# A change to a kernel

A Trainium2 kernel in raw Bass for eight cores. Each change is traced through the code before it is run; then its result is given, and at the end why.

## The inputs

From the reference program:

~~~python
kernel_name = 'mk_rec_standalone_d1_rec_r8_da559a'
_drawn_inputs = setup_inputs
def setup_inputs(seed: int=0):
    np.random.seed(seed)
    _w = jnp.asarray
    def _rec_inputs():
        import jax
        import jax.numpy as jnp
        _rk = jax.random.key(seed)
        r_target_item = -9.80646e-05 + 1.00041 * jax.random.normal(jax.random.fold_in(_rk, 1), (2048, 128), jnp.float32)
        r_history_sequence = -9.97791e-05 + 0.999858 * jax.random.normal(jax.random.fold_in(_rk, 2), (2048, 200, 128), jnp.float32)
        r_mask = jax.random.randint(jax.random.fold_in(_rk, 3), (2048, 200), 0, 2, jnp.int32)
        return (r_target_item, r_history_sequence, r_mask)
    r_target_item, r_history_sequence, r_mask = _rec_inputs()
    def _L0_rec_setup():
        import jax, jax.numpy as jnp
        import numpy as np
        NUM_HEADS = 4
        HEAD_DIM = 32
        SCALE = HEAD_DIM ** 0.5
        key = jax.random.key(seed)
        ks = jax.random.split(key, 7)
        B, L, D = (512, 200, 128)
        return {'target_item': jax.random.normal(ks[0], (B, D), dtype=jnp.float32), 'history_sequence': jax.random.normal(ks[1], (B, L, D), dtype=jnp.float32), 'mask': jax.random.randint(ks[2], (B, L), 0, 2, dtype=jnp.int32), 'W_q': jax.random.normal(ks[3], (D, D), dtype=jnp.float32) * 0.05, 'W_k': jax.random.normal(ks[4], (D, D), dtype=jnp.float32) * 0.05, 'W_v': jax.random.normal(ks[5], (D, D), dtype=jnp.float32) * 0.05, 'W_o': jax.random.normal(ks[6], (D, D), dtype=jnp.float32) * 0.05}
    _L0_rec_all = _L0_rec_setup()
    _L0_rec_in = {k: v for k, v in _L0_rec_all.items() if k in ('W_q', 'W_k', 'W_v', 'W_o')}
    del _L0_rec_all
    return {'r_target_item': r_target_item, 'r_history_sequence': r_history_sequence, 'r_mask': r_mask, 'L0_rec_W_q': _L0_rec_in['W_q'], 'L0_rec_W_k': _L0_rec_in['W_k'], 'L0_rec_W_v': _L0_rec_in['W_v'], 'L0_rec_W_o': _L0_rec_in['W_o']}
def setup_inputs(seed=0):
    import zlib
    import numpy as np
    out = dict(_drawn_inputs(seed))
    spreads = {}
    factors = {}
    for name, (base, spread) in spreads.items():
        noise = np.random.default_rng([zlib.crc32(name.encode()), seed]).standard_normal(out[name].shape)
        drawn = base * np.exp(spread * noise) if base else spread * noise
        out[name] = jnp.asarray(drawn.astype(out[name].dtype))
    for name, factor in factors.items():
        out[name] = (out[name] * factor).astype(out[name].dtype)
    return out
~~~

## The kernel

This version passes the check below.

~~~python
from contextlib import ExitStack
import concourse.bass as bass
from concourse import mybir
P = 128
TILES = 4
A = 4
PAIR = 2
J = 16
QUAD = P // A
GROUP = TILES * A * PAIR
LOADS = [(0, 4), (4, 8), (8, 11), (11, 13)]
NEG = -3.0e38
FLOOR = -1.0e37
def target_attention(nc, consts, hist, hist_end, mask, yT):
    F32 = mybir.dt.float32
    BF16 = mybir.dt.bfloat16
    I32 = mybir.dt.int32
    ALU = mybir.AluOpType
    ACT = mybir.ActivationFunctionType
    AX = mybir.AxisListType
    D, B = yT.shape
    L = mask.shape[1]
    FULL = L // J
    T = FULL + 1
    END = L - FULL * J
    HD = QUAD
    H = D // HD
    NB = D // HD
    M = A * H * PAIR
    HB = H * PAIR
    S = T * QUAD
    GROUPS = B // GROUP
    CG = P // GROUP
    CHUNKS = B // P
    XBUFS = 4
    SCALE = HD ** 0.5
    STEP = P * TILES * D
    assert END * 2 == J and M == QUAD and GROUPS % XBUFS == 0
    WHOLE = GROUPS - 1
    UNITS = [(g, 0, T) for g in range(WHOLE)] + [(GROUPS - 1, 0, 8), (GROUPS - 1, 8, T)]
    A1, B1 = WHOLE, WHOLE + 1
    TURNED = [LOADS] * WHOLE + [[(0, 2), (2, 4), (4, 8), (8, 11), (11, T)]]
    PAIRED = 0
    WARM_UPS = 4
    VISITED = {0: [3, 4], 1: [5, 6]}
    NU = len(UNITS)
    PARTS = [[u for u in range(NU) if UNITS[u][0] == g] for g in range(GROUPS)]
    JOINED = [g for g in range(GROUPS) if len(PARTS[g]) > 1]
    def steps(u):
        return UNITS[u][1:]
    def last_of(u):
        g = UNITS[u][0]
        return g if u == PARTS[g][-1] else None
    def turned_until(g, t):
        return sum(len(TURNED[i]) for i in range(g)) + sum(t0 < t for t0, _ in TURNED[g])
    COPIES = [(tile, a) for tile in range(TILES) for a in range(A)]
    def act_copies(u):
        return {A1: COPIES[0:6], B1: COPIES[0:5]}.get(u, COPIES[0:8])
    def dve_copies(u):
        return {A1: COPIES[6:9], B1: COPIES[5:10]}.get(u, [])
    def pool_copies(u):
        return {A1: COPIES[9:16], B1: COPIES[10:16]}.get(u, COPIES[8:16])
    ctx = ExitStack()
    with ctx:
        def sb(name, shape, dt=F32):
            return ctx.enter_context(nc.sbuf_tensor(name, shape, dt))
        def bank(name):
            return ctx.enter_context(nc.psum_tensor(name, [P, 512], F32))
        def sem(name):
            return ctx.enter_context(nc.semaphore(name))
        x = [sb(f"x{k}", [P, T, TILES, D]) for k in range(XBUFS)]
        xT = [sb(f"xT{k}", [P, T, TILES, NB, QUAD]) for k in range(2)]
        keys = [sb(f"keys{c}", [P, NB, CG * TILES, A, H, PAIR]) for c in range(CHUNKS)]
        probs = [sb(f"probs{k}", [P, T, QUAD]) for k in range(2)]
        probsT = [sb(f"probsT{k}", [P, T, A, HB]) for k in range(2)]
        weights = [sb(f"weights{k}", [P, T, TILES, A, HB]) for k in range(2)]
        negmax = sb("negmax", [P, NU])
        total = sb("total", [P, NU])
        inverse = sb("inverse", [P, GROUPS])
        group_negmax = sb("group_negmax", [P, GROUPS])
        rescale = sb("rescale", [P, NU])
        rescaled = sb("rescaled", [P, NU])
        group_total = sb("group_total", [P, GROUPS])
        factor = sb("factor", [P, NU])
        ctx_part = [sb(f"ctx_part{n}", [P, D]) for n in range(len(JOINED))]
        ctx_rows = [sb(f"ctx_rows{k}", [P, 2, D]) for k in range(2)]
        ctxT = sb("ctxT", [P, GROUPS, TILES * A, H, PAIR])
        y_out = sb("y_out", [P, B])
        mask_in = sb("mask_in", [P, CHUNKS, L], I32)
        masked = [sb(f"masked{c}", [P, T, PAIR, J], BF16) for c in range(CHUNKS)]
        picks = sb("picks", [P, CG * TILES, A, H, PAIR], BF16)
        wrong_half = sb("wrong_half", [P, PAIR])
        ident = sb("ident", [P, P])
        zeros = sb("zeros", [P, 256], BF16)
        tgtT = [sb(f"tgtT{c}", [P, A, CG * TILES, PAIR]) for c in range(CHUNKS)]
        outW = sb("outW", [P, H, D])
        borrowed = x[XBUFS - 1]
        wq, wk, wv, wo = (borrowed[:, 0, i, :] for i in range(4))
        tgt, woT = borrowed[:, 1, 0:CHUNKS, :], borrowed[:, 1, CHUNKS, :]
        packed = borrowed[:, 0:2].rearrange("p t s d -> p (t s d)")[:, 0:(4 + CHUNKS) * D]
        scoreW, *uT = (borrowed[:, i].rearrange("p s d -> p (s d)") for i in range(2, 3 + CHUNKS))
        ps_scores = [bank(f"ps_scores{k}") for k in range(2)]
        ps_ctx = [bank(f"ps_ctx{k}") for k in range(4)]
        ps_trans = bank("ps_trans")
        ps_y = bank("ps_y")
        ps_product, ps_u = ps_ctx, [ps_y, ps_scores[1]]
        x_loaded = [[sem(f"x_loaded{k}_{i}") for i in range(len(LOADS))] for k in range(XBUFS)]
        consts_loaded = sem("consts_loaded")
        mask_loaded = sem("mask_loaded")
        ident_zeroed = sem("ident_zeroed")
        ident_ready = sem("ident_ready")
        picks_zeroed = sem("picks_zeroed")
        picks_ready = sem("picks_ready")
        x_end_zeroed = sem("x_end_zeroed")
        masked_set = sem("masked_set")
        weights_zeroed = sem("weights_zeroed")
        keys_zeroed = sem("keys_zeroed")
        zeros_ready = sem("zeros_ready")
        floor_set = sem("floor_set")
        wrong_half_ready = sem("wrong_half_ready")
        score_product_ready = sem("score_product_ready")
        scoreW_ready = sem("scoreW_ready")
        woT_ready = sem("woT_ready")
        woT_copied = sem("woT_copied")
        out_product_ready = sem("out_product_ready")
        outW_ready = sem("outW_ready")
        tgtT_ready = sem("tgtT_ready")
        tgtT_copied = sem("tgtT_copied")
        u_ready = sem("u_ready")
        uT_ready = sem("uT_ready")
        keys_ready = sem("keys_ready")
        masked_ready = [sem(f"masked_ready{c}") for c in range(CHUNKS)]
        xT_ready = sem("xT_ready")
        scores_ready = sem("scores_ready")
        negmax_ready = sem("negmax_ready")
        exp_ready = sem("exp_ready")
        probsT_ready = sem("probsT_ready")
        inverse_ready = sem("inverse_ready")
        weights_by_act = sem("weights_by_act")
        weights_by_pool = sem("weights_by_pool")
        weights_by_dve = sem("weights_by_dve")
        ctx_ready = sem("ctx_ready")
        joint_step = sem("joint_step")
        group_negmax_ready = sem("group_negmax_ready")
        rescale_ready = sem("rescale_ready")
        factor_ready = sem("factor_ready")
        part_scaled = sem("part_scaled")
        ctx_by_act = sem("ctx_by_act")
        ctx_by_dve = sem("ctx_by_dve")
        ctxT_ready = sem("ctxT_ready")
        ctxT_copied = sem("ctxT_copied")
        y_ready = sem("y_ready")
        y_copied = sem("y_copied")
        y_stored = sem("y_stored")
        def make_masked(engine, c):
            for b2 in range(PAIR):
                engine.tensor_scalar(masked[c][:, 0:FULL, b2, :],
                                     mask_in[:, c, 0:FULL * J].rearrange("p (t j) -> p t j", j=J), 0.0,
                                     wrong_half[:, b2:b2 + 1], ALU.is_equal, ALU.max)
                last = engine.tensor_scalar(masked[c][:, FULL, b2, 0:J:2], mask_in[:, c, FULL * J:L], 0.0,
                                            wrong_half[:, b2:b2 + 1], ALU.is_equal, ALU.max)
            return last
        def ctx_bank(u):
            return ps_ctx[u % 4][:, 0:D]
        def score_columns(u):
            t0, t1 = steps(u)
            return slice(S - (t1 - t0) * QUAD, S)
        def wait_ctx_rows(engine, g):
            if g in JOINED:
                engine.wait_ge(ctx_by_dve, JOINED.index(g) + 1)
            else:
                engine.wait_ge(ctx_by_act, g + 1)
        PROJECTED = [(0, 3), (3, GROUPS)]
        STORED_EARLY = PROJECTED[-1][0] * GROUP
        block = ctx.enter_context(nc.Block())
        @block.sync
        def _(sp):
            def load(g, i):
                k, (t0, t1) = g % XBUFS, LOADS[i]
                whole = min(t1, FULL)
                rows = hist[g][t0 * STEP:whole * STEP].rearrange("(p f) -> p f", p=P)
                sp.dma_start(x[k][:, t0:whole].rearrange("p t s d -> p (t s d)"), rows).then_inc(x_loaded[k][i], 16)
                if t1 == T:
                    if g < XBUFS:
                        sp.wait_ge(x_end_zeroed, k + 1)
                    sp.dma_start(x[k][0:P:2, FULL], hist_end[g]).then_inc(x_loaded[k][i], 16)
            sp.dma_start(packed, consts).then_inc(consts_loaded, 16)
            load(0, 0)
            sp.dma_start(mask_in[:], mask.rearrange("(c p) l -> p c l", p=P)).then_inc(mask_loaded, 16)
            for i in range(1, len(LOADS)):
                load(0, i)
            for g in range(1, GROUPS):
                if g == XBUFS - 1:
                    sp.wait_ge(scores_ready, 1)
                    sp.wait_ge(outW_ready, 1)
                    sp.wait_ge(keys_ready, CG + 1)
                if g >= XBUFS:
                    sp.wait_ge(ctx_ready, PARTS[g - XBUFS][-1] + 1)
                for i in range(len(LOADS)):
                    load(g, i)
            sp.wait_ge(y_copied, len(PROJECTED) - 1)
            sp.dma_start(yT[:, 0:STORED_EARLY], y_out[:, 0:STORED_EARLY]).then_inc(y_stored, 16)
            sp.wait_ge(y_copied, len(PROJECTED))
            sp.dma_start(yT[:, STORED_EARLY:B], y_out[:, STORED_EARLY:B]).then_inc(y_stored, 16)
            sp.wait_ge(y_stored, 32)
        @block.gpsimd
        def _(pool):
            nc.gpsimd.memset(ident[:], 0.0).then_inc(ident_zeroed, 1)
            pool.wait_ge(ident_zeroed, 1)
            nc.gpsimd.affine_select(out=ident[:], in_=ident[:], compare_op=ALU.not_equal, fill=1.0, base=0,
                                    pattern=[[-1, P]], channel_multiplier=1).then_inc(ident_ready, 1)
            nc.gpsimd.memset(picks[:], 0.0).then_inc(picks_zeroed, 1)
            nc.gpsimd.memset(x[0][:, FULL], 0.0).then_inc(x_end_zeroed, 1)
            for c in range(CHUNKS):
                nc.gpsimd.memset(masked[c][:], 1.0).then_inc(masked_set, 1)
            pool.wait_ge(picks_zeroed, 1)
            for b2 in range(PAIR):
                view = picks[:, :, :, :, b2]
                nc.gpsimd.affine_select(out=view, in_=view, compare_op=ALU.not_equal, fill=NEG, base=-b2,
                                        pattern=[[-A * PAIR, CG * TILES], [-PAIR, A], [0, H]],
                                        channel_multiplier=1).then_inc(picks_ready, 1)
            for k in range(1, XBUFS):
                nc.gpsimd.memset(x[k][:, FULL], 0.0).then_inc(x_end_zeroed, 1)
            nc.gpsimd.memset(weights[1][:], 0.0).then_inc(weights_zeroed, 1)
            for c in range(1, CHUNKS):
                nc.gpsimd.memset(keys[c][:], 0.0).then_inc(keys_zeroed, 1)
            pool.wait_ge(mask_loaded, 16)
            pool.wait_ge(masked_set, CHUNKS)
            pool.wait_ge(wrong_half_ready, PAIR)
            make_masked(nc.gpsimd, 1).then_inc(masked_ready[1], 1)
            pool.wait_ge(weights_zeroed, 2)
            pool.wait_ge(masked_ready[1], 1)
            for u in range(NU):
                pool.wait_ge(probsT_ready, u + 1)
                if u >= 2:
                    pool.wait_ge(ctx_ready, u - 1)
                t0, t1 = steps(u)
                for tile, a in pool_copies(u):
                    last = nc.gpsimd.tensor_copy(weights[u % 2][QUAD * a:QUAD * (a + 1), t0:t1, tile, a, :],
                                                 probsT[u % 2][QUAD * tile:QUAD * (tile + 1), t0:t1, a, :])
                last.then_inc(weights_by_pool, 1)
        @block.vector
        def _(dve):
            def transpose_rows(g, t0, t1):
                k = g % XBUFS
                load = sum(end <= t0 for _, end in LOADS)
                dve.wait_ge(x_loaded[k][load], (g // XBUFS + 1) * (32 if t1 == T else 16))
                if t0 == 0 and g >= 2:
                    dve.wait_ge(scores_ready, PARTS[g - 2][-1] + 1)
                nc.vector.transpose(xT[g % 2][:, t0:t1].rearrange("p t s b j -> p (t s b j)"),
                                    x[k][:, t0:t1].rearrange("p t s d -> p (t s d)")).then_inc(xT_ready, 1)
            def take_max(u):
                dve.wait_ge(scores_ready, u + 1)
                nc.vector.reduce_max(negmax[:, u:u + 1], ps_scores[u % 2][:, score_columns(u).start:S + 1], AX.X,
                                     negate=True).then_inc(negmax_ready, 1)
            def transpose_probs(u):
                t0, t1 = steps(u)
                dve.wait_ge(exp_ready, u + 1)
                if u >= 2:
                    dve.wait_ge(weights_by_act, u - 1)
                    dve.wait_ge(weights_by_pool, u - 1)
                nc.vector.transpose(probsT[u % 2][:, t0:t1].rearrange("p t a m -> p (t a m)"),
                                    probs[u % 2][:, t0:t1].rearrange("p t j -> p (t j)")).then_inc(probsT_ready, 1)
                g = last_of(u)
                if g is not None and g not in JOINED:
                    nc.vector.reciprocal(inverse[:, g:g + 1], total[:, u:u + 1]).then_inc(inverse_ready, 1)
            def copy_weights(u):
                t0, t1 = steps(u)
                dve.wait_ge(probsT_ready, u + 1)
                dve.wait_ge(ctx_ready, u - 1)
                for tile, a in dve_copies(u):
                    last = nc.vector.tensor_copy(weights[u % 2][QUAD * a:QUAD * (a + 1), t0:t1, tile, a, :],
                                                 probsT[u % 2][QUAD * tile:QUAD * (tile + 1), t0:t1, a, :])
                last.then_inc(weights_by_dve, 1)
            def joint_max(g):
                parts = slice(PARTS[g][0], PARTS[g][-1] + 1)
                dve.wait_ge(negmax_ready, PARTS[g][-1] + 1)
                nc.vector.tensor_reduce(group_negmax[:, g:g + 1], negmax[:, parts], AX.X,
                                        ALU.min).then_inc(group_negmax_ready, 1)
            def joint_factors(g, step):
                n = JOINED.index(g)
                parts = slice(PARTS[g][0], PARTS[g][-1] + 1)
                if step == 0:
                    dve.wait_ge(rescale_ready, n + 1)
                    dve.wait_ge(exp_ready, PARTS[g][-1] + 1)
                    nc.vector.tensor_tensor(rescaled[:, parts], rescale[:, parts], total[:, parts],
                                            ALU.mult).then_inc(joint_step, 1)
                if step == 1:
                    dve.wait_ge(joint_step, 3 * n + 1)
                    nc.vector.reduce_sum(group_total[:, g:g + 1], rescaled[:, parts], AX.X).then_inc(joint_step, 1)
                if step == 2:
                    dve.wait_ge(joint_step, 3 * n + 2)
                    nc.vector.reciprocal(inverse[:, g:g + 1], group_total[:, g:g + 1]).then_inc(joint_step, 1)
                if step == 3:
                    dve.wait_ge(joint_step, 3 * n + 3)
                    nc.vector.tensor_scalar(factor[:, parts], rescale[:, parts], inverse[:, g:g + 1], None,
                                            ALU.mult).then_inc(factor_ready, 1)
            def join_parts(g):
                n = JOINED.index(g)
                acc = ctx_part[n]
                done = sum(len(PARTS[i]) - 1 for i in JOINED[:n])
                dve.wait_ge(part_scaled, done + 1)
                if g >= 2:
                    dve.wait_ge(ctxT_ready, g - 1)
                for u in PARTS[g][1:]:
                    dve.wait_ge(ctx_ready, u + 1)
                    last = u == PARTS[g][-1]
                    if u != PARTS[g][1]:
                        dve.wait_ge(part_scaled, done + u - PARTS[g][0])
                    op = nc.vector.scalar_tensor_tensor(ctx_rows[g % 2][:, 0, :] if last else acc[:], ctx_bank(u),
                                                        factor[:, u:u + 1], acc[:], ALU.mult, ALU.add)
                    op.then_inc(ctx_by_dve if last else part_scaled, 1)
            def transpose_u(c):
                dve.wait_ge(u_ready, c + 1)
                nc.vector.transpose(uT[c], ps_u[c][:]).then_inc(uT_ready, 1)
            def set_floor(k):
                nc.vector.memset(ps_scores[k][:, S:S + 1], FLOOR).then_inc(floor_set, 1)
            nc.vector.memset(zeros[:], 0.0).then_inc(zeros_ready, 1)
            nc.vector.memset(keys[0][:], 0.0).then_inc(keys_zeroed, 1)
            nc.vector.memset(weights[0][:], 0.0).then_inc(weights_zeroed, 1)
            set_floor(0)
            dve.wait_ge(ident_ready, 1)
            for b2 in range(PAIR):
                nc.vector.reduce_sum(wrong_half[:, b2:b2 + 1], ident[:, 1 - b2:P:PAIR],
                                     AX.X).then_inc(wrong_half_ready, 1)
            first, second, *rest = TURNED[0]
            transpose_rows(0, *first)
            transpose_u(0)
            transpose_u(1)
            dve.wait_ge(uT_ready, 2)
            set_floor(1)
            dve.wait_ge(mask_loaded, 16)
            dve.wait_ge(masked_set, 1)
            dve.wait_ge(wrong_half_ready, PAIR)
            make_masked(nc.vector, 0).then_inc(masked_ready[0], 1)
            for t0, t1 in (second, *rest):
                transpose_rows(0, t0, t1)
            for g in range(1, WHOLE - 1):
                first, second, third, fourth = TURNED[g]
                transpose_rows(g, *first)
                transpose_rows(g, *second)
                take_max(g - 1)
                transpose_rows(g, *third)
                transpose_probs(g - 1)
                transpose_rows(g, *fourth)
            G2, G1 = GROUPS - 2, GROUPS - 1
            first, second, third, fourth = TURNED[G2]
            transpose_rows(G2, *first)
            take_max(G2 - 1)
            transpose_rows(G2, *second)
            transpose_probs(G2 - 1)
            transpose_rows(G2, *third)
            transpose_rows(G2, *fourth)
            first, second, third, fourth, fifth = TURNED[G1]
            transpose_rows(G1, *first)
            take_max(G2)
            transpose_rows(G1, *second)
            transpose_probs(G2)
            transpose_rows(G1, *third)
            transpose_rows(G1, *fourth)
            take_max(A1)
            transpose_rows(G1, *fifth)
            transpose_probs(A1)
            take_max(B1)
            copy_weights(A1)
            joint_max(G1)
            transpose_probs(B1)
            copy_weights(B1)
            for step in range(4):
                joint_factors(G1, step)
            join_parts(G1)
        @block.scalar
        def _(act):
            def exponential(u):
                t0, t1 = steps(u)
                act.wait_ge(negmax_ready, u + 1)
                if u >= 2:
                    act.wait_ge(probsT_ready, u - 1)
                nc.scalar.activation(probs[u % 2][:, t0:t1].rearrange("p t j -> p (t j)"),
                                     ps_scores[u % 2][:, score_columns(u)], ACT.Exp, bias=negmax[:, u:u + 1],
                                     accum_out=total[:, u:u + 1]).then_inc(exp_ready, 1)
            def copy_weights(u, first=0, end=None):
                copies = act_copies(u)
                end = len(copies) if end is None else end
                if first == 0:
                    act.wait_ge(probsT_ready, u + 1)
                    if u < 2:
                        act.wait_ge(weights_zeroed, 2)
                    else:
                        act.wait_ge(ctx_ready, u - 1)
                t0, t1 = steps(u)
                for tile, a in copies[first:end]:
                    last = nc.scalar.copy(weights[u % 2][QUAD * a:QUAD * (a + 1), t0:t1, tile, a, :],
                                          probsT[u % 2][QUAD * tile:QUAD * (tile + 1), t0:t1, a, :])
                if end == len(copies):
                    last.then_inc(weights_by_act, 1)
            def rescale_parts(g):
                parts = slice(PARTS[g][0], PARTS[g][-1] + 1)
                act.wait_ge(group_negmax_ready, JOINED.index(g) + 1)
                nc.scalar.activation(rescale[:, parts], negmax[:, parts], ACT.Exp, bias=group_negmax[:, g:g + 1],
                                     scale=-1.0).then_inc(rescale_ready, 1)
            def scale_first_part(g):
                u, n = PARTS[g][0], JOINED.index(g)
                act.wait_ge(ctx_ready, u + 1)
                act.wait_ge(factor_ready, n + 1)
                nc.scalar.activation(ctx_part[n][:], ctx_bank(u), ACT.Copy,
                                     scale=factor[:, u:u + 1]).then_inc(part_scaled, 1)
            def normalize_ctx(g):
                u = PARTS[g][0]
                act.wait_ge(ctx_ready, u + 1)
                act.wait_ge(inverse_ready, g + 1)
                if g >= 2:
                    act.wait_ge(ctxT_ready, g - 1)
                if u < PAIRED:
                    nc.scalar.activation(ctx_rows[g % 2][:].rearrange("p s d -> p (s d)"), ps_ctx[u % 4][:, 0:2 * D],
                                         ACT.Copy, scale=inverse[:, g:g + 1]).then_inc(ctx_by_act, 1)
                else:
                    nc.scalar.activation(ctx_rows[g % 2][:, 0, :], ctx_bank(u), ACT.Copy,
                                         scale=inverse[:, g:g + 1]).then_inc(ctx_by_act, 1)
            def copy_ctxT(g):
                act.wait_ge(ctxT_ready, g + 1)
                if g < PAIRED:
                    for side in range(2):
                        rows = ps_trans[:, P * side:P * (side + 1)].rearrange("p (k e m) -> p k e m", k=2, e=2)
                        last = nc.scalar.copy(ctxT[:, g].rearrange("p (k e a) h b -> p k e (a h b)", k=2, e=2)[:, :, side],
                                              rows[:, :, side])
                else:
                    last = nc.scalar.copy(ctxT[:, g].rearrange("p n h b -> p (n h b)"), ps_trans[:, 0:P])
                last.then_inc(ctxT_copied, 1)
            def copy_y(n):
                cols = slice(GROUP * PROJECTED[n][0], GROUP * PROJECTED[n][1])
                act.wait_ge(y_ready, n + 1)
                nc.scalar.copy(y_out[:, cols], ps_y[:, cols]).then_inc(y_copied, 1)
            def copy_targetT(c):
                act.wait_ge(tgtT_ready, 1)
                nc.scalar.copy(tgtT[c][:], ps_trans[:, P * c:P * (c + 1)].rearrange(
                    "p (n a b) -> p a n b", a=A, b=PAIR)).then_inc(tgtT_copied, 1)
            def place_keys(c, groups):
                rows_of = range(groups[0] * TILES, (groups[-1] + 1) * TILES)
                n0, n1 = rows_of[0], rows_of[-1] + 1
                for a in range(A):
                    rows = slice(QUAD * a, QUAD * (a + 1))
                    last = nc.scalar.copy(
                        keys[c][rows, :, n0:n1, a].rearrange("p b n h i -> p b h n i"),
                        uT[c][rows].rearrange("p (b h n i) -> p b h n i", b=NB, h=H, i=PAIR)[:, :, :, n0:n1, :])
                last.then_inc(keys_ready, 1)
            for c in range(CHUNKS):
                copy_targetT(c)
            for h in range(H):
                act.wait_ge(score_product_ready, h + 1)
                last = nc.scalar.mul(scoreW.rearrange("p (b h d) -> p b h d", b=NB, h=H)[:, :, h, :],
                                     ps_product[h][:, 0:D].rearrange("p (b d) -> p b d", b=NB), 1.0 / SCALE)
            last.then_inc(scoreW_ready, 1)
            act.wait_ge(woT_ready, 1)
            nc.scalar.copy(woT, ps_trans[:, 2 * P:3 * P]).then_inc(woT_copied, 1)
            act.wait_ge(keys_zeroed, CHUNKS)
            act.wait_ge(uT_ready, 1)
            place_keys(0, [0])
            act.wait_ge(out_product_ready, 1)
            for h in range(H):
                last = nc.scalar.copy(outW[:, h, :], ps_product[h][:, 0:D])
            last.then_inc(outW_ready, 1)
            for gc in range(1, CG):
                place_keys(0, [gc])
            act.wait_ge(uT_ready, 2)
            place_keys(1, range(CG))
            for u in range(WHOLE - 1):
                exponential(u)
                if u >= 2:
                    copy_ctxT(u - 2)
                copy_weights(u)
                if u >= 1:
                    normalize_ctx(u - 1)
            copy_y(0)
            copy_ctxT(WHOLE - 3)
            exponential(WHOLE - 1)
            copy_weights(WHOLE - 1)
            normalize_ctx(WHOLE - 2)
            exponential(A1)
            copy_ctxT(WHOLE - 2)
            copy_weights(A1, 0, 3)
            exponential(B1)
            copy_weights(A1, 3)
            rescale_parts(GROUPS - 1)
            copy_weights(B1)
            normalize_ctx(WHOLE - 1)
            scale_first_part(GROUPS - 1)
            copy_ctxT(WHOLE - 1)
            copy_ctxT(GROUPS - 1)
            copy_y(1)
        @block.tensor
        def _(pe):
            def landing(n):
                pe.br(f"onward_{n}")
                nc.switch_body(f"landing_{n}", valid_engines=[mybir.EngineType.PE])
                pe.wait_ge(ident_ready, 1)
                pe.br(f"returned_{n}")
                nc.switch_body(f"onward_{n}", valid_engines=[mybir.EngineType.PE])
            def visit(n):
                pe.br(f"landing_{n}")
                nc.switch_body(f"returned_{n}", valid_engines=[mybir.EngineType.PE])
            def keep_busy(n, spare):
                for _ in range(n):
                    nc.tensor.matmul(spare, zeros[:, 0:P], zeros[:, 0:spare.shape[1]], start=True, stop=True)
            def scores(u, s0, s1):
                g = UNITS[u][0]
                c, gc = g // CG, g % CG
                t0, t1 = steps(u)
                cols = score_columns(u)
                if s0 == t0:
                    if s0 == 0 and g <= CG:
                        pe.wait_ge(keys_ready, g + 1)
                    if s0 == 0 and gc == 0:
                        pe.wait_ge(masked_ready[c], 1)
                    if u < 2:
                        pe.wait_ge(floor_set, u + 1)
                    if u >= 2:
                        pe.wait_ge(exp_ready, u - 1)
                    nc.tensor.matmul(ps_scores[u % 2][:, cols],
                                     picks[:, gc * TILES:(gc + 1) * TILES].rearrange("p n a h b -> p (n a h b)"),
                                     masked[c][:, t0:t1].rearrange("p t b j -> p (t b j)"),
                                     start=True, stop=False)
                span = slice(cols.start + (s0 - t0) * QUAD, cols.start + (s1 - t0) * QUAD)
                pe.wait_ge(xT_ready, turned_until(g, s1))
                for b in range(NB):
                    for tile in range(TILES):
                        last = nc.tensor.matmul(ps_scores[u % 2][QUAD * tile:QUAD * (tile + 1), span],
                                                keys[c][:, b, gc * TILES + tile].rearrange("p a h i -> p (a h i)"),
                                                xT[g % 2][:, s0:s1, tile, b, :], start=False,
                                                stop=(s1 == t1 and b == NB - 1), tile_position=(0, QUAD * tile))
                if s1 == t1:
                    last.then_inc(scores_ready, 1)
            def weighted(u, s0, s1):
                g = UNITS[u][0]
                t0, t1 = steps(u)
                if u == 0:
                    pe.wait_ge(outW_ready, 1)
                if s0 == t0:
                    pe.wait_ge(weights_by_act, u + 1)
                    pe.wait_ge(weights_by_pool, u + 1)
                    if dve_copies(u):
                        pe.wait_ge(weights_by_dve, u - A1 + 1)
                for t in range(s0, s1):
                    if u < PAIRED:
                        for tile in range(0, TILES, 2):
                            op = nc.tensor.matmul(ps_ctx[u % 4][QUAD * tile:QUAD * (tile + 2), 0:2 * D],
                                                  weights[u % 2][:, t, tile:tile + 2].rearrange("p s a m -> p (s a m)"),
                                                  x[g % XBUFS][:, t, tile:tile + 2, :].rearrange("p s d -> p (s d)"),
                                                  start=(t == t0), stop=(t == t1 - 1), tile_position=(0, QUAD * tile))
                        continue
                    for tile in range(TILES):
                        op = nc.tensor.matmul(ctx_bank(u)[QUAD * tile:QUAD * (tile + 1), :],
                                              weights[u % 2][:, t, tile].rearrange("p a m -> p (a m)"),
                                              x[g % XBUFS][:, t, tile, :],
                                              start=(t == t0), stop=(t == t1 - 1), tile_position=(0, QUAD * tile))
                if s1 == t1:
                    op.then_inc(ctx_ready, 1)
            def transpose_ctx(g):
                wait_ctx_rows(pe, g)
                if g >= 1:
                    pe.wait_ge(ctxT_copied, g)
                for side in range(2 if g < PAIRED else 1):
                    last = nc.tensor.transpose(ps_trans[:, P * side:P * (side + 1)], ctx_rows[g % 2][:, side, :], ident[:])
                last.then_inc(ctxT_ready, 1)
            def project(n):
                g0, g1 = PROJECTED[n]
                pe.wait_ge(ctxT_copied, g1)
                if n == 0:
                    pe.wait_ge(uT_ready, 1)
                else:
                    pe.wait_ge(y_copied, n)
                for h in range(H):
                    last = nc.tensor.matmul(ps_y[:, GROUP * g0:GROUP * g1], outW[:, h, :], ctxT[:, g0:g1, :, h, :],
                                            start=(h == 0), stop=(h == H - 1))
                last.then_inc(y_ready, 1)
            visit(2)
            pe.wait_ge(ident_ready, 1)
            pe.wait_ge(consts_loaded, 16)
            for c in range(CHUNKS):
                last = nc.tensor.transpose(ps_trans[:, P * c:P * (c + 1)], tgt[:, c, :], ident[:])
            last.then_inc(tgtT_ready, 1)
            for h in range(H):
                rows = slice(HD * h, HD * (h + 1))
                nc.tensor.matmul(ps_product[h][:, 0:D], wq[rows, :], wk[rows, :], start=True, stop=True,
                                 tile_position=(HD * h, 0)).then_inc(score_product_ready, 1)
            pe.wait_ge(scoreW_ready, 1)
            for c in range(CHUNKS):
                pe.wait_ge(tgtT_copied, c + 1)
                nc.tensor.matmul(ps_u[c][:], tgtT[c][:].rearrange("p a n b -> p (a n b)"), scoreW,
                                 start=True, stop=True).then_inc(u_ready, 1)
            nc.tensor.transpose(ps_trans[:, 2 * P:3 * P], wo, ident[:]).then_inc(woT_ready, 1)
            pe.wait_ge(zeros_ready, 1)
            pe.wait_ge(uT_ready, 1)
            keep_busy(WARM_UPS, ps_y[:, 0:256])
            pe.wait_ge(woT_copied, 1)
            for h in range(H):
                rows = slice(HD * h, HD * (h + 1))
                last = nc.tensor.matmul(ps_product[h][:, 0:D], wv[rows, :], woT[rows, :], start=True, stop=True,
                                        tile_position=(HD * h, 0))
            last.then_inc(out_product_ready, 1)
            pe.wait_ge(picks_ready, PAIR)
            for u in range(WHOLE - 1):
                if u == WHOLE - 2:
                    project(0)
                for n in VISITED.get(u, []):
                    visit(n)
                scores(u, 0, T)
                if u >= 2:
                    landing(u)
                if u >= 2:
                    transpose_ctx(u - 2)
                if u >= 1:
                    weighted(u - 1, 0, 7)
                    if u < WHOLE - 2:
                        pe.wait_ge(xT_ready, turned_until(u + 1, 8))
                    weighted(u - 1, 7, T)
            landing(WHOLE - 1)
            scores(WHOLE - 1, 0, 8)
            scores(WHOLE - 1, 8, T)
            transpose_ctx(WHOLE - 3)
            weighted(WHOLE - 2, 0, T)
            scores(A1, 0, 4)
            scores(A1, 4, 8)
            transpose_ctx(WHOLE - 2)
            weighted(WHOLE - 1, 0, 4)
            scores(B1, 8, 11)
            weighted(WHOLE - 1, 4, 8)
            scores(B1, 11, T)
            weighted(WHOLE - 1, 8, T)
            weighted(A1, 0, 8)
            weighted(B1, 8, T)
            transpose_ctx(WHOLE - 1)
            transpose_ctx(GROUPS - 1)
            project(1)
NCORES = 8
def kernel(r_target_item, r_history_sequence, r_mask, L0_rec_W_q, L0_rec_W_k, L0_rec_W_v, L0_rec_W_o):
    import numpy as np
    from concourse.bass_utils import run_bass_kernel_spmd
    target, history, mask = (np.asarray(a) for a in (r_target_item, r_history_sequence, r_mask))
    b, l, d = history.shape
    rows = b // NCORES
    full = l // J * J
    h = history.reshape(NCORES, rows // GROUP, TILES, A * PAIR, l, d)
    main = h[..., :full, :].reshape(NCORES, rows // GROUP, TILES, A * PAIR, full // J, J, d)
    main = main.transpose(0, 1, 3, 5, 4, 2, 6).reshape(NCORES, rows // GROUP, P, full // J, TILES * d)
    main = np.concatenate([np.ascontiguousarray(main[:, :, :, t0:min(t1, full // J)]).reshape(
        NCORES, rows // GROUP, -1) for t0, t1 in LOADS], axis=-1)
    end = np.ascontiguousarray(h[..., full:, :].transpose(0, 1, 3, 4, 2, 5)).reshape(
        NCORES, rows // GROUP, A * PAIR * (l - full), TILES, d)
    maps = []
    for i in range(NCORES):
        part = slice(i * rows, (i + 1) * rows)
        consts = np.concatenate([L0_rec_W_q, L0_rec_W_k, L0_rec_W_v, L0_rec_W_o, *target[part].reshape(-1, P, d)], axis=1)
        maps.append({"consts": np.ascontiguousarray(consts), "hist": main[i], "hist_end": end[i],
                     "mask": np.ascontiguousarray(mask[part])})
    nc = bass.Bass("TRN2", target_bir_lowering=False)
    args = [nc.dram_tensor(name, a.shape, mybir.dt.from_np(a.dtype), kind="ExternalInput").ap()
            for name, a in maps[0].items()]
    yT = nc.dram_tensor("yT", (d, rows), mybir.dt.float32, kind="ExternalOutput").ap()
    target_attention(nc, *args, yT)
    results = run_bass_kernel_spmd(nc, maps, core_ids=list(range(NCORES))).results
    return np.concatenate([np.ascontiguousarray(results[i]["yT"].T) for i in range(NCORES)], axis=0)
~~~

## The check

Each version is built for the chip and then run in the instruction-level simulator with its race detector on. The run must end, and the outputs must be finite and agree with the reference within bounds. A version can fail by a data race, a semaphore race, a deadlock, NaN or inf, wrong values, a read of memory that it has not written, or a refusal by the build. The simulator fills memory that was never written with NaN and refuses most reads of bytes that still belong to an earlier tile.

## Change 1, to the kernel above

~~~diff
--- before.py
+++ after.py
@@ -39,10 +39,9 @@
     WHOLE = GROUPS - 1
     UNITS = [(g, 0, T) for g in range(WHOLE)] + [(GROUPS - 1, 0, 8), (GROUPS - 1, 8, T)]
     A1, B1 = WHOLE, WHOLE + 1
-    TURNED = [LOADS] * WHOLE + [[(0, 2), (2, 4), (4, 8), (8, 11), (11, T)]]
-    PAIRED = 0
+    TURNED = [[(0, 2), (2, 4), (4, 8), (8, 11), (11, T)]] * GROUPS
     WARM_UPS = 4
-    VISITED = {0: [3, 4], 1: [5, 6]}
+    LANDING_IN = {2: 2, 3: 3, 4: 4, 5: 6, 6: 7}
     NU = len(UNITS)
     PARTS = [[u for u in range(NU) if UNITS[u][0] == g] for g in range(GROUPS)]
     JOINED = [g for g in range(GROUPS) if len(PARTS[g]) > 1]
@@ -55,9 +54,9 @@
         return sum(len(TURNED[i]) for i in range(g)) + sum(t0 < t for t0, _ in TURNED[g])
     COPIES = [(tile, a) for tile in range(TILES) for a in range(A)]
     def act_copies(u):
-        return {A1: COPIES[0:6], B1: COPIES[0:5]}.get(u, COPIES[0:8])
+        return {A1: COPIES[0:4], B1: COPIES[0:5]}.get(u, COPIES[0:8])
     def dve_copies(u):
-        return {A1: COPIES[6:9], B1: COPIES[5:10]}.get(u, [])
+        return {A1: COPIES[4:9], B1: COPIES[5:10]}.get(u, [])
     def pool_copies(u):
         return {A1: COPIES[9:16], B1: COPIES[10:16]}.get(u, COPIES[8:16])
     ctx = ExitStack()
@@ -83,7 +82,7 @@
         group_total = sb("group_total", [P, GROUPS])
         factor = sb("factor", [P, NU])
         ctx_part = [sb(f"ctx_part{n}", [P, D]) for n in range(len(JOINED))]
-        ctx_rows = [sb(f"ctx_rows{k}", [P, 2, D]) for k in range(2)]
+        ctx_rows = [sb(f"ctx_rows{k}", [P, D]) for k in range(2)]
         ctxT = sb("ctxT", [P, GROUPS, TILES * A, H, PAIR])
         y_out = sb("y_out", [P, B])
         mask_in = sb("mask_in", [P, CHUNKS, L], I32)
@@ -165,6 +164,8 @@
         def score_columns(u):
             t0, t1 = steps(u)
             return slice(S - (t1 - t0) * QUAD, S)
+        def trans_columns(g):
+            return ps_trans[:, P * (g % 2):P * (g % 2 + 1)]
         def wait_ctx_rows(engine, g):
             if g in JOINED:
                 engine.wait_ge(ctx_by_dve, JOINED.index(g) + 1)
@@ -307,7 +308,7 @@
                     last = u == PARTS[g][-1]
                     if u != PARTS[g][1]:
                         dve.wait_ge(part_scaled, done + u - PARTS[g][0])
-                    op = nc.vector.scalar_tensor_tensor(ctx_rows[g % 2][:, 0, :] if last else acc[:], ctx_bank(u),
+                    op = nc.vector.scalar_tensor_tensor(ctx_rows[g % 2][:] if last else acc[:], ctx_bank(u),
                                                         factor[:, u:u + 1], acc[:], ALU.mult, ALU.add)
                     op.then_inc(ctx_by_dve if last else part_scaled, 1)
             def transpose_u(c):
@@ -335,27 +336,20 @@
             make_masked(nc.vector, 0).then_inc(masked_ready[0], 1)
             for t0, t1 in (second, *rest):
                 transpose_rows(0, t0, t1)
-            for g in range(1, WHOLE - 1):
-                first, second, third, fourth = TURNED[g]
+            for g in range(1, WHOLE):
+                first, second, *rest = TURNED[g]
                 transpose_rows(g, *first)
+                take_max(g - 1)
                 transpose_rows(g, *second)
-                take_max(g - 1)
-                transpose_rows(g, *third)
                 transpose_probs(g - 1)
-                transpose_rows(g, *fourth)
+                for t0, t1 in rest:
+                    transpose_rows(g, t0, t1)
             G2, G1 = GROUPS - 2, GROUPS - 1
-            first, second, third, fourth = TURNED[G2]
-            transpose_rows(G2, *first)
-            take_max(G2 - 1)
-            transpose_rows(G2, *second)
-            transpose_probs(G2 - 1)
-            transpose_rows(G2, *third)
-            transpose_rows(G2, *fourth)
             first, second, third, fourth, fifth = TURNED[G1]
+            take_max(G2)
             transpose_rows(G1, *first)
-            take_max(G2)
+            transpose_probs(G2)
             transpose_rows(G1, *second)
-            transpose_probs(G2)
             transpose_rows(G1, *third)
             transpose_rows(G1, *fourth)
             take_max(A1)
@@ -411,22 +405,11 @@
                 act.wait_ge(inverse_ready, g + 1)
                 if g >= 2:
                     act.wait_ge(ctxT_ready, g - 1)
-                if u < PAIRED:
-                    nc.scalar.activation(ctx_rows[g % 2][:].rearrange("p s d -> p (s d)"), ps_ctx[u % 4][:, 0:2 * D],
-                                         ACT.Copy, scale=inverse[:, g:g + 1]).then_inc(ctx_by_act, 1)
-                else:
-                    nc.scalar.activation(ctx_rows[g % 2][:, 0, :], ctx_bank(u), ACT.Copy,
-                                         scale=inverse[:, g:g + 1]).then_inc(ctx_by_act, 1)
+                nc.scalar.activation(ctx_rows[g % 2][:], ctx_bank(u), ACT.Copy,
+                                     scale=inverse[:, g:g + 1]).then_inc(ctx_by_act, 1)
             def copy_ctxT(g):
                 act.wait_ge(ctxT_ready, g + 1)
-                if g < PAIRED:
-                    for side in range(2):
-                        rows = ps_trans[:, P * side:P * (side + 1)].rearrange("p (k e m) -> p k e m", k=2, e=2)
-                        last = nc.scalar.copy(ctxT[:, g].rearrange("p (k e a) h b -> p k e (a h b)", k=2, e=2)[:, :, side],
-                                              rows[:, :, side])
-                else:
-                    last = nc.scalar.copy(ctxT[:, g].rearrange("p n h b -> p (n h b)"), ps_trans[:, 0:P])
-                last.then_inc(ctxT_copied, 1)
+                nc.scalar.copy(ctxT[:, g].rearrange("p n h b -> p (n h b)"), trans_columns(g)).then_inc(ctxT_copied, 1)
             def copy_y(n):
                 cols = slice(GROUP * PROJECTED[n][0], GROUP * PROJECTED[n][1])
                 act.wait_ge(y_ready, n + 1)
@@ -476,11 +459,11 @@
             exponential(WHOLE - 1)
             copy_weights(WHOLE - 1)
             normalize_ctx(WHOLE - 2)
+            copy_ctxT(WHOLE - 2)
             exponential(A1)
-            copy_ctxT(WHOLE - 2)
-            copy_weights(A1, 0, 3)
+            copy_weights(A1, 0, 2)
             exponential(B1)
-            copy_weights(A1, 3)
+            copy_weights(A1, 2)
             rescale_parts(GROUPS - 1)
             copy_weights(B1)
             normalize_ctx(WHOLE - 1)
@@ -541,13 +524,6 @@
                     if dve_copies(u):
                         pe.wait_ge(weights_by_dve, u - A1 + 1)
                 for t in range(s0, s1):
-                    if u < PAIRED:
-                        for tile in range(0, TILES, 2):
-                            op = nc.tensor.matmul(ps_ctx[u % 4][QUAD * tile:QUAD * (tile + 2), 0:2 * D],
-                                                  weights[u % 2][:, t, tile:tile + 2].rearrange("p s a m -> p (s a m)"),
-                                                  x[g % XBUFS][:, t, tile:tile + 2, :].rearrange("p s d -> p (s d)"),
-                                                  start=(t == t0), stop=(t == t1 - 1), tile_position=(0, QUAD * tile))
-                        continue
                     for tile in range(TILES):
                         op = nc.tensor.matmul(ctx_bank(u)[QUAD * tile:QUAD * (tile + 1), :],
                                               weights[u % 2][:, t, tile].rearrange("p a m -> p (a m)"),
@@ -557,11 +533,9 @@
                     op.then_inc(ctx_ready, 1)
             def transpose_ctx(g):
                 wait_ctx_rows(pe, g)
-                if g >= 1:
-                    pe.wait_ge(ctxT_copied, g)
-                for side in range(2 if g < PAIRED else 1):
-                    last = nc.tensor.transpose(ps_trans[:, P * side:P * (side + 1)], ctx_rows[g % 2][:, side, :], ident[:])
-                last.then_inc(ctxT_ready, 1)
+                if g >= 2:
+                    pe.wait_ge(ctxT_copied, g - 1)
+                nc.tensor.transpose(trans_columns(g), ctx_rows[g % 2][:], ident[:]).then_inc(ctxT_ready, 1)
             def project(n):
                 g0, g1 = PROJECTED[n]
                 pe.wait_ge(ctxT_copied, g1)
@@ -599,34 +573,37 @@
                                         tile_position=(HD * h, 0))
             last.then_inc(out_product_ready, 1)
             pe.wait_ge(picks_ready, PAIR)
-            for u in range(WHOLE - 1):
+            visit(3)
+            for u in range(WHOLE):
+                if u >= 1:
+                    weighted(u - 1, 0, 6)
                 if u == WHOLE - 2:
                     project(0)
-                for n in VISITED.get(u, []):
-                    visit(n)
-                scores(u, 0, T)
-                if u >= 2:
-                    landing(u)
+                    landing(5)
+                scores(u, 0, 8)
                 if u >= 2:
                     transpose_ctx(u - 2)
-                if u >= 1:
-                    weighted(u - 1, 0, 7)
-                    if u < WHOLE - 2:
-                        pe.wait_ge(xT_ready, turned_until(u + 1, 8))
-                    weighted(u - 1, 7, T)
-            landing(WHOLE - 1)
-            scores(WHOLE - 1, 0, 8)
-            scores(WHOLE - 1, 8, T)
-            transpose_ctx(WHOLE - 3)
-            weighted(WHOLE - 2, 0, T)
+                    if u in LANDING_IN:
+                        landing(LANDING_IN[u])
+                if 1 <= u < WHOLE - 1:
+                    weighted(u - 1, 6, 9)
+                scores(u, 8, T)
+                if u < WHOLE - 1:
+                    visit(4 + u)
+                if 1 <= u < WHOLE - 1:
+                    pe.wait_ge(xT_ready, turned_until(u + 1, 2))
+                    weighted(u - 1, 9, T)
+            weighted(WHOLE - 2, 6, T)
             scores(A1, 0, 4)
+            weighted(WHOLE - 1, 0, 4)
             scores(A1, 4, 8)
             transpose_ctx(WHOLE - 2)
-            weighted(WHOLE - 1, 0, 4)
+            landing(8)
+            weighted(WHOLE - 1, 4, 10)
             scores(B1, 8, 11)
-            weighted(WHOLE - 1, 4, 8)
             scores(B1, 11, T)
-            weighted(WHOLE - 1, 8, T)
+            landing(9)
+            weighted(WHOLE - 1, 10, T)
             weighted(A1, 0, 8)
             weighted(B1, 8, T)
             transpose_ctx(WHOLE - 1)
~~~

### Trace

1. Hunks in order, with GROUPS=8, WHOLE=7, T=13, A1=7, B1=8, S=416.
 - `TURNED` gives every group five pieces. `PAIRED` and `VISITED` go; `LANDING_IN` comes.
 - For A1, ACT copies 0:4 and DVE copies 4:9.
 - `ctx_rows` shrinks to [P, D]. `trans_columns(g)` picks columns 0:128 or 128:256 of `ps_trans`.
 - `join_parts`, `normalize_ctx`, `copy_ctxT` and `weighted` lose the paired form.
 - The DVE loop runs g=1..6 with `take_max` earlier, and `take_max(G2)` leads the tail.
 - ACT does `copy_ctxT(WHOLE - 2)` before `exponential(A1)`, and splits A1's copies at 2.
 - `transpose_ctx(g)` waits `ctxT_copied >= g - 1` for g >= 2, where it waited `g` for g >= 1.
 - The PE loop covers u=0..6 with scores split 0:8 and 8:T, weighted interleaved, and landings and visits moved.

2. Turned pieces are (0,2),(2,4),(4,8),(8,11),(11,13). In `transpose_rows`, `load` is the number of LOADS ends <= t0, giving 0,0,1,2,3. Piece (2,4) waits on load 0, which holds t 0..3. The last piece waits 32 per round, matching the two DMAs. `turned_until(g, 8)` is 5g+3, which covers t<8, and `turned_until(g, 13)` is 5g+5. For A1, `scores(A1,0,4)` waits 37 and `scores(A1,4,8)` waits 38. B1 waits 39 and 40. Each read slice of `xT` is written by then. The WAR on `xT[g % 2]` keeps its wait on `scores_ready` at t0==0, and later pieces follow on the same queue.

3. Are branch labels consistent? Visits are 2, 3, then 4+u for u=0..5, so 4..9. Landings are 2,3,4 at u=2,3,4; 5 and 6 at u=5; 7 at u=6; then 8 and 9. Every visit has one landing and no label repeats. Each landing waits on `ident_ready >= 1`, met long before.

4. Can the PE loop deadlock? First trip: u=0 runs scores(0), needing keys, mask, picks and xT(0). At u=1, `weighted(0,0,6)` needs weights(0): DVE g=1 does the first piece, `take_max(0)`, the second piece, then `transpose_probs(0)` after ACT's exp(0). None of these needs scores(1).
 Middle trip u=4: weighted(3) needs ACT's iteration 3, which holds `copy_ctxT(1)`. That needs transpose_ctx(1), issued by PE in iteration 3. transpose_ctx(1) needs normalize(1) from ACT iteration 2, which needs weighted(1), finished by PE in iteration 2. The added xT wait there is for group 3's first piece; it needs scores(1), x[3] and DVE's finished g=2. x[3] waits only on scores 0, outW and keys. For group 4 the load needs ctx_ready 1, reached at u=1. No cycle appears.
 u=5: `project(0)` needs ctxT_copied 3; copy_ctxT(2) precedes ACT's weights(4), already awaited.
 u=6: weighted(5) needs DVE g=6 `take_max(5)` and probs(5); scores(5) is complete. Progress holds.

5. Does the ACT tail with `copy_ctxT(5)` ahead of `exponential(A1)` block? transpose_ctx(5) stands after `scores(A1,4,8)` and `weighted(6,0,4)`. The former needs exp(5) and DVE's pieces of group 7 up to t=8, which precede `take_max(A1)` on DVE. The latter needs weights(6), copied before `normalize_ctx(5)`. Neither needs exp(A1), so this wait is met. Then exp(A1), the last turned piece, scores(B1), exp(B1) and DVE's A1 copies follow in that order.

6. Weights of A1: act 0:4, dve 4:9, pool 9:16 cover all sixteen once. ACT finishes them in slices 0:2 and 2:4, and increments `weights_by_act` only at the end. PE waits on all three counters before `weighted(A1)`. The single DVE increment for A1 meets `u - A1 + 1 = 1`.

7. Accumulation: split scores keep one `start=True` mask matmul per unit, at s0==t0. The interleaved weighted matmuls go to `ps_ctx` banks. The Trainium skill's PSUM page says a first matmul clears bits only over its own bank and quadrants, so the interleaving harms neither group. Bank `ps_ctx[u % 4]` is reused after normalize(u-4), which lies before weights(u) on ACT; for A1 it is bank 3 and for B1 bank 0.

8. `ctx_rows` reuse: normalize(g) waits `ctxT_ready >= g - 1`, so transpose(g-2) has read that buffer. `join_parts(7)` waits 6, so transpose(5) has read `ctx_rows[1]`. The new [P, D] shape matches all writers and the reader.

9. `ps_trans` is still one bank. The relaxed wait lets transpose(g) start once copy(g-2) is done, while ACT may be reading g-1 from the other half. Is copy(g-1) ordered before transpose(g) some other way? For g=1..5, `wait_ctx_rows` needs `ctx_by_act >= g + 1`, from normalize(g). On ACT, copy_ctxT(g-1) precedes normalize(g): iteration g+1 has copy_ctxT(g-1), eight copies, then normalize(g). For g=5: copy_ctxT(4), exp(6), weights(6), normalize(5). For g=6: copy_ctxT(5) precedes normalize(6). ACT is strict FIFO, one instruction's work following another, so those trips look ordered.

10. Now the last trip, g=7, which is in `JOINED`. The wait is `ctx_by_dve >= 1`, plus `ctxT_copied >= 6`, which is copy_ctxT(5). `ctx_by_dve` comes from `join_parts(7)`, which waits on `part_scaled 1`, `ctxT_ready >= 6` and ctx_ready of B1. `part_scaled` comes from ACT's `scale_first_part`, and that stands before `copy_ctxT(WHOLE - 1)`. So nothing in the chain includes the completion of copy_ctxT(6). The old wait `ctxT_copied >= 7` did.

11. Do the two overlap in practice? PE issues transpose(6) right after weighted(B1), then waits only on the DVE join. ACT starts copy_ctxT(6), reading columns 0:128, when transpose(6) completes. DVE starts its join when weighted(B1) completes, in parallel with transpose(6). After the 128-column join, PE writes columns 128:256 of all four quadrants of the same bank. Both follow the same event by a few hundred nanoseconds, so overlap is likely. The bytes are disjoint, but the PSUM page states that two engines on one bank and quadrant collide even at different addresses, and that the guard must be by bank.

12. Other shared banks: `project(1)` writes columns 96:256 of `ps_y` only after `y_copied >= 1`, so that bank stays guarded despite disjoint columns. The DVE and ACT reads of a score bank stay ordered by `negmax_ready`.

13. Weighing: schedule, labels, pieces and copies all close. The single open fault is transpose_ctx(7) writing `ps_trans` unordered against copy_ctxT(6). It should be reported as a PSUM bank conflict; a detector that compares bytes only would let the version through.

Verdict before the run: it fails with a data race (chance of passing: 30 in 100).

### Result

The version failed with a data race.

~~~text
PsumBankConflict: PSUM bank conflict (core 0): PE WRITE(ps_trans) and the earlier Activation READ(ps_trans) both use PSUM bank 6, partitions 0-31, and nothing orders them: the earlier instruction is Activation instruction #122 and engine PE is only synchronized with Activation instructions through #121.
Prior Instruction I-613 : ACT TensorCopy out=[dt.float32@ctxT_set+768:[[1024, 128], [1, 128]]] in=[dt.float32@ps_trans_set:[[512, 128], [1, 128]]]  update:S[ctxT_copied]++1
Current Instruction I-1480 :  PE Matmult out=[dt.float32@ps_trans_set+128:[[512, 128], [1, 128]]] in=[dt.float32@ident_set:[[128, 128], [1, 128]], dt.float32@ctx_rows1_set:[[128, 128], [1, 128]]] start_tensor_calc=True stop_tensor_calc=True is_transpose=True tile_size=(128, 128) tile_position=(0, 0)  update:S[ctxT_ready]++1
~~~

## Trying a fix

Step 10 found this. PE I-1480 is `transpose_ctx(7)` writing `ps_trans+128` from `ctx_rows1`. Activation I-613, instruction #122, is `copy_ctxT(6)`, reading bank 6 into `ctxT+768`; PE holds only #121. A repair must make the joined group's transpose wait for `ctxT_copied >= 7`.

~~~diff
--- before.py
+++ after.py
@@ -535,5 +535,5 @@
                 wait_ctx_rows(pe, g)
                 if g >= 2:
-                    pe.wait_ge(ctxT_copied, g - 1)
+                    pe.wait_ge(ctxT_copied, g if g in JOINED else g - 1)
                 nc.tensor.transpose(trans_columns(g), ctx_rows[g % 2][:], ident[:]).then_inc(ctxT_ready, 1)
             def project(n):
~~~

Group 7 now waits for the seventh copy, which is `copy_ctxT(6)`. That copy needs only `transpose_ctx(6)`, already issued, so no cycle forms. Groups 1 to 6 stay ordered through `ctx_by_act`, because each `normalize_ctx(g)` follows `copy_ctxT(g - 1)` on ACT. Only `copy_ctxT(7)`, `project(1)`, `copy_y(1)` and the last store follow the reported instruction, and all have counted waits, so a hidden second fault is unlikely. Chance of passing: 94 in 100.

The patched version passed the check.

The run confirms that ordering group 7's transpose after `copy_ctxT(6)` cures the fault; the patched version was not run on a chip. It gives up that pair's overlap and keeps the alternating columns. "must" is too strong: another bank would also do, or the same wait in `join_parts`. "needs only `transpose_ctx(6)`" is false: on ACT, `scale_first_part` stands ahead, waiting for `factor_ready`.

## Why change 1 failed

The deciding rule is on the Trainium skill's PSUM page: guard by bank × quadrant, since two engines on disjoint columns still collide. Before the change, `pe.wait_ge(ctxT_copied, g)` ordered each transpose after the previous copy, the joined group included. A chip could be harmed whenever the two overlap: wrong reads and error 1004. Whether they overlap was not run on a chip.

The trace in hindsight. The forecast was right. Step 10 decided it, and the patched version's pass bears it out.

Step 4 is false in "x[3] waits only on scores 0, outW and keys": the end DMA also has `sp.wait_ge(x_end_zeroed, k + 1)`, which is 4.

Step 5 is false in "follow in that order": the last turned piece needs no `exp(A1)`, and DVE's A1 copies need no `exp(B1)`.

Step 1 is false in that `join_parts` loses a paired form: it had none and only drops an index. `transpose_ctx`, which did lose one, is named there for its wait alone.

Step 3 is false in "met long before" for landing 2: `visit(2)` opens the PE program, so its wait on `ident_ready` is PE's first.

None of these changes the verdict. Step 11's "a few hundred nanoseconds" is a guess, and its account leaves out `factor_ready`, awaited by `scale_first_part` ahead of the copy, and `part_scaled`, awaited by the join. The result settles the doubt in step 13: the detector reports by bank, although the columns differ.

To carry over. When a change double-buffers inside one PSUM bank and loosens the reuse wait by one, check every trip for another chain that orders the reader before the writer, above all a trip whose data comes from a different engine: disjoint columns do not separate two engines in one bank and quadrant.
